# A change to a kernel

A Trainium2 kernel in raw Bass. Each change is traced through the code before it is run; then its result is given, and at the end why.

## The inputs

The reference program's inputs, by name, type and shape:

~~~text
L0_attn_x: float32 [4, 512, 128]
L0_attn_WQ: float32 [128, 128]
L0_attn_WK: float32 [128, 128]
L0_attn_WV: float32 [128, 128]
L0_attn_WO: float32 [128, 128]
L0_ffn_Wr: float32 [128, 8]
L0_ffn_W1: float32 [8, 128, 512]
L0_ffn_b1: float32 [8, 512]
L0_ffn_W2: float32 [8, 512, 128]
L0_ffn_b2: float32 [8, 128]
L1_attn_ln1_g: float32 [128]
L1_attn_ln1_b: float32 [128]
L1_attn_Wq: float32 [128, 1024]
L1_attn_bq: float32 [1024]
L1_attn_Wk: float32 [128, 1024]
L1_attn_bk: float32 [1024]
L1_attn_Wv: float32 [128, 1024]
L1_attn_bv: float32 [1024]
L1_attn_Wg: float32 [128, 1024]
L1_attn_bg: float32 [1024]
L1_attn_decay_logit: float32 [16]
L1_attn_Wo: float32 [1024, 128]
L1_attn_bo: float32 [128]
L1_attn_ln2_g: float32 [128]
L1_attn_ln2_b: float32 [128]
L1_attn_W1: float32 [128, 512]
L1_attn_b1: float32 [512]
L1_attn_W2: float32 [512, 128]
L1_attn_b2: float32 [128]
L1_ffn_w1_w: float32 [512, 128]
L1_ffn_w1_s: float32 [512]
L1_ffn_w2_w: float32 [512, 128]
L1_ffn_w2_s: float32 [512]
L1_ffn_h1_w: float32 [512, 512]
L1_ffn_h1_s: float32 [512]
L1_ffn_h2_w: float32 [512, 512]
L1_ffn_h2_s: float32 [512]
L1_ffn_w3_w: float32 [128, 512]
L1_ffn_w3_s: float32 [128]
~~~

## The kernel

This version passes the check below. Parts that the changes do not touch are left out, as marked.

~~~python
from contextlib import ExitStack
import concourse.bass as bass
from concourse import mybir
ALU = mybir.AluOpType
ACT = mybir.ActivationFunctionType
AXX = mybir.AxisListType.X
F32 = mybir.dt.float32
F32R = mybir.dt.float32r
BF16 = mybir.dt.bfloat16
U32 = mybir.dt.uint32
P = 128
NB = 4
TB = 4
SEQ = TB * P
NT = NB * TB
H = 16
DK = P // H
NG = 4
E = 8
TOPK = 2
CAP = int(NB * SEQ * 1.25 / E)
SLOTS = TOPK * CAP
ST = SLOTS // P
HALF = SLOTS // 2
FF = 4
LF = 8
EPS = 1e-5
DUMP = E * SLOTS
NEG = -1e30
NM = 2 * NG
MXU = (0, 1, 3, 5)
OU = (2, 4, 6, 7)
RSU = 1 + 2 * TB
N_CONST = 4 * P + 16 + 2 * NT + 8 + 3
TURN2_AT = 5
COLS = [("ln1_g", 1), ("ln1_b", 1), ("ln2_g", 1), ("ln2_b", 1), ("bq", LF), ("bk", LF), ("bv", LF), ("bg", LF),
        ("decay_logit", LF), ("b1", FF), ("w1_s", FF), ("w2_s", FF), ("h1_s", FF), ("h2_s", FF), ("eb1", E * FF)]
COL = {}
# ... lines 39 to 42 left out
N_COLS = _at
ROWS = ["bo", "b2", "w3_s"] + [f"eb2_{e}" for e in range(E)]
ROW = {n: i for i, n in enumerate(ROWS)}
def TURN(b):
    return b * 3 + 3 if isinstance(b, int) and b == NB - 1 else b * 3 + 4
def VAR(b):
    return b * 4 + 4 if isinstance(b, int) and b == NB - 1 else b * 4 + 6
def build(nc, d):
    ctx = ExitStack()
    with ctx:
        def sb(name, shape, dt=F32):
            return ctx.enter_context(nc.sbuf_tensor(name, shape, dt))
        def sem(name):
            return ctx.enter_context(nc.semaphore(name))
        ps = ctx.enter_context(nc.psum_tensor("ps", [P, 8, 512], F32))
        X = sb("X", [P, NT, P])
# ... lines 59 to 63 left out
        slot_base = const[:, 4 * P:4 * P + 16]
        dump_row = const[:, 4 * P + 16:4 * P + 16 + 2 * NT]
        iota8 = const[:, 4 * P + 16 + 2 * NT:4 * P + 24 + 2 * NT]
        c0 = 4 * P + 24 + 2 * NT
        q_part, k_part, k_one = const[:, c0:c0 + 1], const[:, c0 + 1:c0 + 2], const[:, c0 + 2:c0 + 3]
        identb = sb("identb", [P, P], BF16)
# ... lines 70 to 73 left out
        mhalf = sb("mhalf", [P, 4])
        decay = sb("decay", [P, LF])
        wq = sb("wq", [P, P])
        wk = sb("wk", [P, P])
        wv = sb("wv", [P, P])
        wo = sb("wo", [P, P])
        WQS = sb("WQS", [P, H, 4, DK])
        WKS = sb("WKS", [P, H, 4, DK])
        xnT = sb("xnT", [P, NB * SEQ])
        V = sb("V", [P, TB * H, 32])
        rq = sb("rq", [P, SEQ], F32R)
        rk = sb("rk", [P, SEQ], F32R)
        QS = sb("QS", [P, 2, SEQ], F32R)
        KS = sb("KS", [P, 2, SEQ], F32R)
        QM = sb("QM", [P, 2, SEQ], F32R)
        mx = sb("mx", [P, TB, 4])
        MX = sb("MX", [P, TB, 4, 32], F32R)
        PT = sb("PT", [P, 4, TB, SEQ])
        rden = sb("rden", [P, TB * 4])
        O = sb("O", [P, TB, P])
        VR = sb("VR", [P, NT, P])
        OG = sb("OG", [P, SEQ])
        OT = sb("OT", [P, SEQ])
        stats = sb("stats", [P, 4, 6])
        mv = sb("mv", [P, 4, 2])
        veps = sb("veps", [P, 4])
        rstd = sb("rstd", [P, 4])
        xn = sb("xn", [P, TB, P])
        wr = sb("wr", [P, E])
        xn2T = sb("xn2T", [P, SEQ])
        lg = sb("lg", [P, TB, E])
        top = sb("top", [P, TB, 8])
# ... lines 106 to 108 left out
        ohb = sb("ohb", [P, 8, 8], BF16)
        seen = sb("seen", [P, TB + 1, 16])
        seenb = sb("seenb", [P, TB, 16], BF16)
        rank = sb("rank", [P, 8, 8])
        sel = sb("sel", [P, 8, 8])
        keep = sb("keep", [P, 8])
        pos = sb("pos", [P, 8])
        pos2 = sb("pos2", [P, 8])
        posS = sb("posS", [P, 8], U32)
        posG = sb("posG", [P, 2 * NT], U32)
        dl = sb("dl", [P, TB])
        ex = sb("ex", [P, TB])
        w1t = sb("w1t", [P, TB])
        wts = sb("wts", [P, 2 * NT])
        zero = sb("zero", [P, 10 * P])
        W1 = sb("W1", [P, 2, FF * P])
        W2 = sb("W2", [P, 2, FF, P])
        XS = sb("XS", [P, 2, ST, P])
        XST = sb("XST", [P, 2, SLOTS])
        HT = sb("HT", [P, 2, FF, SLOTS])
        YS = zero[:, :].rearrange("p (s j n) -> p s j n", s=2, n=P)
        G = HT[:, :, :, :].rearrange("p s f n -> p (s f n)")[:, 0:2 * NT * P].rearrange("p (n c) -> p n c", c=P)
        lw = {n: sb("lw_" + n, [P, LF * P]) for n in ("Wq", "Wk", "Wv", "Wg")}
        lwo = sb("lwo", [P, LF, P])
        lw1 = sb("lw1", [P, FF * P])
        lw2 = sb("lw2", [P, FF, P])
        fw1 = sb("fw1", [P, FF * P])
        fw2 = sb("fw2", [P, FF * P])
        fh1 = sb("fh1", [P, FF, FF * P])
        fh2 = sb("fh2", [P, FF, FF * P])
        fw3 = sb("fw3", [P, FF, P])
        u = VR[:, 0 * TB:1 * TB, :]
        ubo = VR[:, 1 * TB:2 * TB, :]
        r = VR[:, 2 * TB:3 * TB, :]
        rx = VR[:, 3 * TB:4 * TB, :]
        aT = sb("aT", [P, SEQ])
        vs = xnT[:, 0:0 + 2 * SEQ].rearrange("p (a n) -> p a n", a=2)
        gs = xnT[:, 2 * SEQ:2 * SEQ + 2 * SEQ].rearrange("p (a n) -> p a n", a=2)
        Vflat = V[:, :, :].rearrange("p n k -> p (n k)")
        kv = OG[:, :]
        st = Vflat[:, 0:0 + 2 * SEQ].rearrange("p (a n) -> p a n", a=2)
        qg = Vflat[:, 2 * SEQ:2 * SEQ + 2 * SEQ].rearrange("p (a n) -> p a n", a=2)
        xp = O[:, :, :]
        aT2 = xn2T[:, :]
        sl = XST[:, :, 0:SEQ]
        oT = PT[:, 0:2, :, :].rearrange("p i j n -> p (i j) n")
        hA = PT[:, 2, :, :]
        hB = PT[:, 3, :, :]
        yo = sb("yo", [P, TB, P])
        xs_dram = nc.dram_tensor("xs_dram", [DUMP + TOPK * NB * SEQ, P], F32, kind="Internal").ap()
        ys_dram = nc.dram_tensor("ys_dram", [DUMP, P], F32, kind="Internal").ap()
        x_in = [sem(f"x_in{b}") for b in range(NB)]
        par_in = sem("par_in")
        w0_in = sem("w0_in")
        w1_in = sem("w1_in")
        setup = sem("setup")
        bfc = sem("bfc")
        dve0 = sem("dve0")
        var0, rs0, xn0, tp0, tc0, vp0, vc0 = (sem(n) for n in ("var0", "rs0", "xn0", "tp0", "tc0", "vp0", "vc0"))
        l0 = sem("l0")
        lA = sem("lA")
        rs_full, rs_free = sem("rs_full"), sem("rs_free")
        parts = sem("parts")
        mx_done = sem("mx_done")
        m_full, m_done = sem("m_full"), sem("m_done")
        ts_full, exp_done = sem("ts_full"), sem("exp_done")
        pv_done, v_ready = sem("pv_done"), sem("v_ready")
        varA, rsA, xnA = sem("varA"), sem("rsA"), sem("xnA")
        og_done, lT = sem("og_done"), sem("lT")
        e_full, e_done = sem("e_full"), sem("e_done")
        oh_done, dl_done, ex_done, pos_done = sem("oh_done"), sem("dl_done"), sem("ex_done"), sem("pos_done")
        zeroed, scattered = sem("zeroed"), sem("scattered")
        ew_in = [sem(f"ew_in{s}") for s in range(2)]
        xs_in = [sem(f"xs_in{s}") for s in range(2)]
        xt_full, xt_done = sem("xt_full"), sem("xt_done")
        h_full, h_done = sem("h_full"), sem("h_done")
        y_full, y_done = sem("y_full"), sem("y_done")
        ys_out = [sem(f"ys_out{s}") for s in range(2)]
        gathered, rows_here = sem("gathered"), sem("rows_here")
        lC = sem("lC")
        v_paced, g_paced = sem("v_paced"), sem("g_paced")
        varC, rsC, lnC = sem("varC"), sem("rsC"), sem("lnC")
        t_full, t_done = sem("t_full"), sem("t_done")
# ... lines 192 to 199 left out
        y_out, out_done = sem("y_out"), sem("out_done")
        bank = [ps[:, i, :] for i in range(8)]
        tp_bank = bank[7]
        def tiles(ap):
            return ap.rearrange("p (t n) -> p t n", n=P)
        block = ctx.enter_context(nc.Block())
        @block.sync
        def _(sp):
            x_v = d["x"].rearrange("(b t p) n -> b p t n", t=TB, p=P)
            for b in range(NB):
                sp.dma_start(X[:, b * TB:(b + 1) * TB, :], x_v[b]).then_inc(x_in[b], 16)
                if b == 0:
                    sp.dma_start(const[:, :], d["const"]).then_inc(par_in, 16)
                    sp.dma_start(cols[:, :], d["cols"]).then_inc(par_in, 16)
                    for t, n in ((wq, "WQ"), (wk, "WK"), (wv, "WV"), (wo, "WO"), (wr, "Wr")):
                        sp.dma_start(t[:, :], d[n]).then_inc(w0_in, 16)
            for i, n in enumerate(("bo", "b2", "w3_s")):
                sp.dma_start(rows[:, i, :], d[n].partition_broadcast(P)).then_inc(w1_in, 16)
            for e in range(E):
                sp.dma_start(rows[:, 3 + e, :], d["eb2"][e].partition_broadcast(P)).then_inc(w1_in, 16)
            sp.wait_ge(setup, 3)
            zv = xs_dram[0:DUMP, :].rearrange("(p r) n -> p (r n)", p=P)
            for i in range(4):
                sp.dma_start(zv[:, i * 10 * P:(i + 1) * 10 * P], zero[:, :]).then_inc(zeroed, 16)
            for n in ("Wq", "Wk", "Wv", "Wg"):
                sp.dma_start(lw[n][:, :], d[n]).then_inc(w1_in, 16)
            sp.dma_start(lwo[:, :, :], d["Wo"].rearrange("(f p) n -> p f n", p=P)).then_inc(w1_in, 16)
            for t, n in ((lw1, "W1"), (fw1, "w1_w"), (fw2, "w2_w")):
                sp.dma_start(t[:, :], d[n]).then_inc(w1_in, 16)
            for t, n in ((lw2, "W2"), (fh1, "h1_w"), (fh2, "h2_w"), (fw3, "w3_w")):
                sp.dma_start(t[:, :, :], d[n].rearrange("(f p) n -> p f n", p=P)).then_inc(w1_in, 16)
            with sp.Fori(0, E // 2) as it:
                for s in range(2):
                    x = it * 2 + s
                    sp.wait_ge(y_full, x + 1)
                    sp.dma_start(W1[:, s, :], d["eW1"][bass.ts(x, P), :]).then_inc(ew_in[s], 16)
                    sp.dma_start(W2[:, s, :, :], d["eW2"][bass.ts(x, FF * P), :]
                                 .rearrange("(f p) n -> p f n", p=P)).then_inc(ew_in[s], 16)
                    sp.wait_ge(scattered, 16 * TOPK * NT)
                    sp.wait_ge(xt_full, x + 1)
                    sp.dma_start(XS[:, s, :, :], xs_dram[bass.ts(x, SLOTS), :]
                                 .rearrange("(j p) n -> p j n", p=P)).then_inc(xs_in[s], 16)
            with sp.Fori(0, NB) as b:
                sp.wait_ge(y_out, b + 1)
                sp.dma_start(d["out"][bass.ts(b, SEQ), :].rearrange("(t p) n -> p t n", p=P),
                             yo[:, :, :]).then_inc(out_done, 16)
            sp.wait_ge(out_done, 16 * NB)
        @block.gpsimd
        def _(g):
            g.memset(zero[:, :], 0.0).then_inc(setup, 1)
            g.memset(mhalf[:, :], -0.5).then_inc(setup, 1)
            g.memset(V[:, :, :], 0.0).then_inc(setup, 1)
            g.memset(WQS[:, :, 3:4, :], 0.0).then_inc(setup, 1)
            g.memset(WKS[:, :, 3:4, :], 0.0).then_inc(setup, 1)
            g.memset(onesb[:, :], 1.0).then_inc(setup, 1)
            g.memset(seen[:, TB, :], 0.0).then_inc(setup, 1)
            g.wait_ge(w0_in, 80)
            for c in range(3):
                g.tensor_copy(WQS[:, :, c, :], wq[:, :].rearrange("p (h k) -> p h k", k=DK)).then_inc(setup, 1)
                g.tensor_copy(WKS[:, :, c, :], wk[:, :].rearrange("p (h k) -> p h k", k=DK)).then_inc(setup, 1)
            g.wait_ge(setup, 13)
            g.memset(V[:, :, DK:DK + 1], 1.0).then_inc(setup, 1)
            g.wait_ge(setup, 14)
            def rsqrt(seen_sem, done_sem, value):
                g.wait_ge(seen_sem, value)
                g.tensor_tensor(rstd[:, :], veps[:, :], mhalf[:, :], ALU.pow).then_inc(done_sem, 1)
            for b in range(NB):
                rsqrt(var0, rs0, b + 1)
            g.wait_ge(zeroed, 64)
            with g.Fori(0, NB) as b:
                rsqrt(varA, rsA, b + 1)
                g.wait_ge(pos_done, b + 1)
                g.sem_inc(g_paced, 1)
                for t in range(TB):
                    for k in range(TOPK):
                        g.indirect_dma_start(
                            out=xs_dram, out_offset=bass.IndirectOffsetOnAxis(ap=posS[:, 2 * t + k:2 * t + k + 1], axis=0),
                            in_=xn[:, t, :], in_offset=None).then_inc(scattered, 16)
            g.wait_ge(ys_out[0], 16 * E // 2)
            g.wait_ge(ys_out[1], 16 * E // 2)
            def gather(b):
                for i in range(2 * TB):
                    c = b * 2 * TB + i
                    g.indirect_dma_start(
                        out=G[:, c, :], out_offset=None, in_=ys_dram,
                        in_offset=bass.IndirectOffsetOnAxis(ap=posG[:, c:c + 1], axis=0)).then_inc(gathered, 16)
            def gather_end(b):
                g.wait_ge(gathered, 16 * 2 * TB * (b + 1))
                g.sem_inc(rows_here, 1)
            def add_bo(c):
                g.wait_ge(u_in, c + 1)
                g.tensor_tensor(ubo[:, :, :], u[:, :, :],
                                rows[:, ROW["bo"]:ROW["bo"] + 1, :].to_broadcast([P, TB, P]), ALU.add).then_inc(ubo_done, 1)
            def add_b2(c):
                g.wait_ge(rx_in, c + 1)
                g.tensor_tensor(rx[:, :, :], rx[:, :, :],
                                rows[:, ROW["b2"]:ROW["b2"] + 1, :].to_broadcast([P, TB, P]), ALU.add).then_inc(rx_done, 1)
            gather(0)
            gather_end(0)
            rsqrt(varC, rsC, 1)
            rsqrt(varC, rsC, 2)
            add_bo(0)
            gather(1)
            gather_end(1)
            rsqrt(varC, rsC, 3)
            rsqrt(varC, rsC, 4)
            gather(2)
            rsqrt(varC, rsC, 5)
            add_b2(0)
            add_bo(1)
# ... lines 310 to 312 left out
            def layer1(b, attn, prep):
                rsqrt(varC, rsC, VAR(b))
                if attn:
                    rsqrt(varC, rsC, VAR(b) + 1)
                    add_b2(b + 1)
                if prep:
                    rsqrt(varC, rsC, VAR(b) + 2)
                    rsqrt(varC, rsC, VAR(b) + 3)
                    add_bo(b + 2)
            with g.Fori(0, NB - 2) as b:
                layer1(b, True, True)
            layer1(NB - 2, True, False)
            layer1(NB - 1, False, False)
        @block.scalar
        def _(act):
            act.wait_ge(par_in, 32)
            act.activation(identb[:, :], const[:, 0:P], ACT.Copy).then_inc(bfc, 1)
            act.activation(maskb[:, :], const[:, P:2 * P], ACT.Copy).then_inc(bfc, 1)
            act.activation(maskTb[:, :], const[:, 2 * P:3 * P], ACT.Copy).then_inc(bfc, 1)
            act.activation(trib[:, :], tri_f, ACT.Copy).then_inc(bfc, 1)
            act.activation(decay[:, :], cols[:, COL["decay_logit"]:COL["decay_logit"] + LF], ACT.Sigmoid).then_inc(bfc, 1)
            act.wait_ge(setup, 14)
            for b in range(NB):
                act.wait_ge(tp0, b + 1)
                act.activation(xnT[:, b * SEQ:(b + 1) * SEQ], bank[b % 2], ACT.Copy).then_inc(tc0, 1)
                act.wait_ge(vp0, b + 1)
                act.activation(VR[:, b * TB:(b + 1) * TB, :], tiles(bank[2 + b % 2]), ACT.Copy).then_inc(vc0, 1)
            def round_parts(b, g):
                slot = (g * RSU) % 2
                act.wait_ge(rs_full, b * NG * RSU + g * RSU + 1)
                act.activation(rq[:, :], ps[:, 2 * slot, :], ACT.Identity).then_inc(parts, 1)
                act.activation(rk[:, :], ps[:, 2 * slot + 1, :], ACT.Identity, bias=k_one).then_inc(parts, 1)
            def gate_exp(tb):
                act.wait_ge(dl_done, tb + 1)
                act.activation(ex[:, :], dl[:, :], ACT.Exp).then_inc(ex_done, 1)
            def store_sums(b, g):
                act.wait_ge(pv_done, b * 2 * NG + 2 * g + 4)
                act.activation(OG[:, :], bank[6], ACT.Identity).then_inc(og_done, 1)
            def attention(b, tail, following):
                act.activation(V[:, :, 0:DK], VR[:, bass.ts(b, TB), :].rearrange("p t (h k) -> p (t h) k", k=DK),
                               ACT.Identity).then_inc(v_ready, 1)
                for g in range(NG):
                    if g < NG - 1:
                        round_parts(b, g + 1)
                    elif following:
                        round_parts(b + 1, 0)
                    for i in range(4):
                        hh = g * 4 + i
                        if i % 2 == 0:
                            act.wait_ge(pv_done, b * 2 * NG + hh // 2 + 1)
                        for j in range(TB):
                            n = hh * TB + j
                            act.wait_ge(ts_full, b * H * TB + n + 1)
                            act.activation(PT[:, i, j, j * P:SEQ], ps[:, 4 + n % 2, 0:SEQ - j * P], ACT.Exp,
                                           scale=float(DK) ** -0.5).then_inc(exp_done, 1)
                        if g and i == 1:
                            store_sums(b, g - 1)
                    if tail and g == 1:
                        gate_exp(b - 1)
                store_sums(b, NG - 1)
            act.wait_ge(vc0, NB)
            round_parts(0, 0)
            attention(0, False, True)
            with act.Fori(1, NB - 1) as b:
                attention(b, True, True)
            attention(NB - 1, True, False)
            gate_exp(NB - 1)
            with act.Fori(0, E // 2) as it:
                for s in range(2):
                    x = it * 2 + s
                    for f in range(FF):
                        act.wait_ge(h_full, x * FF + f + 1)
                        act.activation(HT[:, s, f, :].rearrange("p (a n) -> p a n", a=2),
                                       ps[:, 2 * (f % 2):2 * (f % 2) + 2, 0:HALF], ACT.Gelu,
                                       bias=cols[:, bass.ds(x * FF + (COL["eb1"] + f), 1)]).then_inc(h_done, 1)
                    act.wait_ge(y_done, x + 2)
                    act.dma_start(ys_dram[bass.ts(x, SLOTS), :].rearrange("(j p) n -> p j n", p=P),
                                  YS[:, s, :, :]).then_inc(ys_out[s], 16)
            def col(name, f=0):
                return cols[:, COL[name] + f:COL[name] + f + 1]
            def turned(n, dst, **kw):
                act.wait_ge(t_full, n)
                act.activation(dst, bank[4], ACT.Identity, **kw).then_inc(t_done, 1)
            def attn_in(n):
                turned(n, aT[:, :], scale=col("ln1_g"), bias=col("ln1_b"))
            def ffn_in(n):
                turned(n, aT2, scale=col("ln2_g"), bias=col("ln2_b"))
            def vg(c, f):
                if f >= 2:
                    act.wait_ge(k_done, c * LF + f - 1)
                    act.wait_ge(q_done, c * LF + f - 1)
                act.wait_ge(qkvg, c * 4 * LF + 4 * f + 1)
                act.activation(vs[:, f % 2, :], bank[0], ACT.Identity, bias=col("bv", f)).then_inc(v_done, 1)
                act.wait_ge(qkvg, c * 4 * LF + 4 * f + 3)
                act.activation(gs[:, f % 2, :], bank[2], ACT.Sigmoid, bias=col("bg", f)).then_inc(g_done, 1)
            def layer1(b, attn, prep):
                def hidden(n, dst, **kw):
                    act.wait_ge(hid_full, b * 12 + n + 1)
                    act.activation(dst, bank[6 + n % 2], ACT.Gelu, **kw).then_inc(hid_done, 1)
# ... lines 412 to 422 left out
                for f in range(FF):
                    act.wait_ge(a_full, b * 2 * FF + 2 * f + 1)
                    if f >= 2:
                        act.wait_ge(a_done, b * FF + f - 1)
                    act.activation(sl[:, f % 2, :], bank[f % 2], ACT.Silu, scale=col("w1_s", f)).then_inc(sl_done, 1)
                for f in range(FF):
                    hidden(4 + f, hB[:, f, :], scale=col("h1_s", f))
# ... lines 430 to 439 left out
            ffn_in(3)
            with act.Fori(0, NB - 2) as b:
                layer1(b, True, True)
            layer1(NB - 2, True, False)
            layer1(NB - 1, False, False)
        @block.vector
        def _(v):
            v.sem_inc(rs_free, 2)
            v.sem_inc(exp_done, 2)
            v.sem_inc(pv_done, 2)
            v.sem_inc(hid_done, 1)
            v.sem_inc(xt_done, 1)
            v.sem_inc(h_done, 2)
            v.sem_inc(y_done, 1)
            v.sem_inc(y_full, 2)
            v.sem_inc(xt_full, 2)
            class Order:
                def __init__(self, s, n, it):
                    self.s, self.n, self.it, self.k = s, n, it, 0
                def __call__(self, ins):
                    self.k += 1
                    ins.then_inc(self.s, 1)
                    v.wait_ge(self.s, self.it * self.n + self.k)
            def ln_stats(src, link, var_s):
                v.sem_inc(v_paced, 1)
                for t in range(TB):
                    ins = v.bn_stats(stats[:, t, :], src(t))
                link(ins)
                v.sem_inc(v_paced, 1)
                for t in range(TB):
                    ins = v.bn_aggr(mv[:, t, :], stats[:, t, :])
                link(ins)
                v.tensor_scalar(veps[:, :], mv[:, :, 1], EPS, None, ALU.add).then_inc(var_s, 1)
            def ln_apply(src, dst, rs_s, value, done):
                v.wait_ge(rs_s, value)
                for t in range(TB):
                    ins = v.tensor_scalar(dst(t), src(t), mv[:, t, 0:1], rstd[:, t:t + 1], ALU.subtract, ALU.mult)
                ins.then_inc(done, 1)
            def layernorm(src, dst, link, var_s, rs_s, value, done):
                ln_stats(src, link, var_s)
                ln_apply(src, dst, rs_s, value, done)
            o0 = Order(l0, 0, 0)
            for b in range(NB):
                v.wait_ge(x_in[b], 16)
                if b:
                    v.wait_ge(tp0, b)
                layernorm(lambda t: X[:, b * TB + t, :], lambda t: xn[:, t, :], o0, var0, rs0, b + 1, xn0)
            v.wait_ge(setup, 14)
            v.wait_ge(par_in, 32)
            v.memset(MX[:, :, :, :].bitcast(F32), 0.0).then_inc(l0, 1)
            v.wait_ge(l0, 2 * NB + 1)
            NLA = 2 * NG
            NLT = 22
            def make_parts(b, g):
                u0 = g * RSU
                slot = u0 % 2
                v.wait_ge(parts, b * 2 * NG + 2 * g + 2)
                v.scalar_tensor_tensor(out=QS[:, g % 2, :], in0=rq[:, :].bitcast(F32), scalar=q_part,
                                       in1=ps[:, 2 * slot, :], op0=ALU.mult, op1=ALU.add)
                v.scalar_tensor_tensor(out=KS[:, g % 2, :], in0=rk[:, :].bitcast(F32), scalar=k_part,
                                       in1=ps[:, 2 * slot + 1, :], op0=ALU.mult, op1=ALU.add).then_inc(rs_free, 1)
            def row_max(b, g, n):
                t, hp = n // 2, n % 2
                use = g * RSU + 1 + n
                slot = use % 2
                v.wait_ge(rs_full, b * NG * RSU + use + 1)
                v.tensor_reduce(mx[:, t, 2 * hp:2 * hp + 2], ps[:, 2 * slot:2 * slot + 2, 0:(t + 1) * P],
                                AXX, ALU.max).then_inc(rs_free, 1)
            def minus_max(b, g, link):
                v.wait_ge(rs_free, b * NG * RSU + (g + 1) * RSU + 2)
                link(v.tensor_scalar(MX[:, :, :, 24], mx[:, :, :], -1.0, None, ALU.mult))
                v.scalar_tensor_tensor(out=MX[:, :, :, 25], in0=mx[:, :, :], scalar=-1.0,
                                       in1=MX[:, :, :, 24].bitcast(F32), op0=ALU.mult,
                                       op1=ALU.subtract).then_inc(mx_done, 1)
            def add_max(b, g):
                v.wait_ge(m_full, b * NM + MXU[g] + 1)
                v.tensor_tensor(QM[:, g % 2, :], QS[:, g % 2, :].bitcast(F32), tp_bank, ALU.add).then_inc(m_done, 1)
            def attention(b, tail, following):
                link = Order(lA, NLA, b)
                def normalise(g):
                    v.wait_ge(m_full, b * NM + OU[g] + 1)
                    o = tp_bank.rearrange("p (t i k) -> p t i k", t=TB, i=4)
                    rd = rden[:, :].rearrange("p (t i) -> p t i", t=TB)
                    link(v.reciprocal(rd, o[:, :, :, DK]))
                    for t in range(TB):
                        ins = v.tensor_tensor(
                            O[:, t, g * 32:(g + 1) * 32].rearrange("p (i k) -> p i k", k=DK), o[:, t, :, 0:DK],
                            rd[:, t, :].rearrange("p (i a) -> p i a", a=1).to_broadcast([P, 4, DK]), ALU.mult)
                    ins.then_inc(m_done, 1)
                for g in range(NG):
                    minus_max(b, g, link)
                    add_max(b, g)
                    unit = (b, g + 1) if g < NG - 1 else (b + 1, 0) if following else None
                    if unit:
                        make_parts(*unit)
                    for n in range(8):
                        if unit:
                            row_max(*unit, n)
                        if n == 5 and g:
                            normalise(g - 1)
                        if tail and (g, n) in TAIL_AT:
                            tail(TAIL_AT[g, n])
                normalise(NG - 1)
                assert link.k == NLA, link.k
            TAIL_AT = {(0, 1): "turn", (0, 5): "stats", (0, 6): "norm", (1, 1): "turn2", (1, 5): "choose", (2, 1): "place"}
            def tail_of(b):
                link = Order(lT, NLT, b)
                def xt(t):
                    return X[:, bass.ds(b * TB + t, 1), :].rearrange("p a n -> p (a n)")
                def piece(name):
                    parts_of[name]()
                def turn():
                    v.wait_ge(e_full, b * 5 + 1)
                    v.tensor_copy(OT[:, :], tp_bank).then_inc(e_done, 1)
                def stats_():
                    v.wait_ge(e_full, b * 5 + 2)
                    xb = X[:, bass.ts(b, TB), :]
                    v.tensor_tensor(xb, tiles(tp_bank), xb, ALU.add).then_inc(e_done, 1)
                    v.wait_ge(e_done, b * 5 + 2)
                    ln_stats(xt, link, varA)
                def norm():
                    v.wait_ge(scattered, b * 16 * TOPK * TB)
                    ln_apply(xt, lambda t: xn[:, t, :], rsA, b + 1, xnA)
                def turn2():
                    v.wait_ge(e_full, b * 5 + 3)
                    v.tensor_copy(xn2T[:, :], tp_bank).then_inc(e_done, 1)
# ... lines 566 to 626 left out
            with v.Fori(0, E // 2) as it:
                for s in range(2):
                    x = it * 2 + s
                    v.wait_ge(xt_full, x + 3)
                    v.tensor_copy(XST[:, s, 0:512], bank[6])
                    v.tensor_copy(XST[:, s, 512:SLOTS], bank[7][:, 0:P]).then_inc(xt_done, 1)
                    v.wait_ge(y_full, x + 3)
                    v.wait_ge(ys_out[s], it * 16)
# ... lines 635 to 637 left out
            def prepare(c, ln, link):
                def tile_x(t):
                    return X[:, bass.ds(c * TB + t, 1), :].rearrange("p a n -> p (a n)")
                def combine():
                    v.wait_ge(rows_here, c + 1)
                    for k in range(2):
                        for t in range(TB):
                            xt = tile_x(t)
                            gt = G[:, bass.ds(c * 2 * TB + (2 * t + k), 1), :].rearrange("p a n -> p (a n)")
                            wt = wts[:, bass.ds(c * 2 * TB + (2 * t + k), 1)]
                            ins = v.scalar_tensor_tensor(out=xt, in0=gt, scalar=wt, in1=xt, op0=ALU.mult, op1=ALU.add)
                        link(ins)
                def stats1():
                    ln_stats(tile_x, link, varC)
                def apply1(first=isinstance(c, int) and c == 0):
                    if not first:
                        v.wait_ge(ubo_done, c)
                    ln_apply(tile_x, lambda t: u[:, t, :], rsC, ln + 1, u_in)
                def stats2():
                    v.wait_ge(u_in, c + 1)
                    ln_stats(lambda t: u[:, t, :], link, varC)
                def apply2():
                    ln_apply(lambda t: u[:, t, :], lambda t: xp[:, t, :], rsC, ln + 2, lnC)
# ... lines 661 to 677 left out
            def residual(c, row, ln, link):
                v.wait_ge(row_full, row)
                v.wait_ge(ubo_done, c + 1)
                v.tensor_tensor(r[:, :, :], tiles(bank[5]), ubo[:, :, :], ALU.add).then_inc(row_done, 1)
                v.wait_ge(row_done, row)
                ln_stats(lambda t: r[:, t, :], link, varC)
                v.tensor_tensor(rx[:, :, :], r[:, :, :], X[:, bass.ts(c, TB), :], ALU.add).then_inc(rx_in, 1)
                ln_apply(lambda t: r[:, t, :], lambda t: xn[:, t, :], rsC, ln + 1, lnC)
            def layer1(b, attn, prep, link):
                xb = X[:, bass.ts(b, TB), :]
                def tile_x(t):
                    return X[:, bass.ds(b * TB + t, 1), :].rearrange("p a n -> p (a n)")
                def second():
                    v.wait_ge(row_full, b * 3 + 2)
                    v.wait_ge(rx_done, b + 1)
                    v.tensor_tensor(xb, tiles(bank[5]), rx[:, :, :], ALU.add).then_inc(row_done, 1)
                    v.wait_ge(row_done, b * 3 + 2)
                    ln_stats(tile_x, link, varC)
                def second_apply():
                    ln_apply(tile_x, lambda t: xn[:, t, :], rsC, VAR(b), lnC)
# ... lines 698 to 707 left out
                for f in range(FF):
                    v.wait_ge(a_full, b * 2 * FF + 2 * f + 2)
                    v.wait_ge(sl_done, b * FF + f + 1)
                    v.scalar_tensor_tensor(out=hA[:, f, :], in0=bank[2 + f % 2],
                                           scalar=cols[:, COL["w2_s"] + f:COL["w2_s"] + f + 1],
                                           in1=sl[:, f % 2, :], op0=ALU.mult, op1=ALU.mult).then_inc(a_done, 1)
                if attn:
                    residual(b + 1, b * 3 + 3, VAR(b), link)
                if prep:
                    for piece in prepare(b + 2, VAR(b) + 1, link):
                        piece()
                v.wait_ge(row_full, b * 3 + (4 if attn else 3))
                v.wait_ge(out_done, b * 16)
                v.tensor_tensor(yo[:, :, :], tiles(bank[5]),
                                rows[:, ROW["w3_s"]:ROW["w3_s"] + 1, :].to_broadcast([P, TB, P]),
                                ALU.mult).then_inc(row_done, 1)
                v.wait_ge(row_done, b * 3 + (4 if attn else 3))
                v.tensor_tensor(yo[:, :, :], yo[:, :, :], xb, ALU.add).then_inc(y_out, 1)
            link = Order(lP, 0, 0)
# ... lines 727 to 729 left out
            for f in range(LF):
                attend(0, f, link)
                if f >= 2 and pieces:
                    pieces.pop(0)()
            residual(0, 1, 4, link)
            NLC = LF + 2 + 2 + 2 + 4
            with v.Fori(0, NB - 2) as b:
                link = Order(lC, NLC, b)
                layer1(b, True, True, link)
                assert link.k == NLC, link.k
            link = Order(lE, 0, 0)
            layer1(NB - 2, True, False, link)
            layer1(NB - 1, False, False, link)
        @block.tensor
        def _(pe):
            pe.wait_ge(par_in, 32)
            pe.wait_ge(w0_in, 80)
            for b in range(NB):
                pe.wait_ge(xn0, b + 1)
                if b >= 2:
                    pe.wait_ge(tc0, b - 1)
                for t in range(TB):
                    mm = pe.transpose(bank[b % 2][:, t * P:(t + 1) * P], xn[:, t, :], ident)
                mm.then_inc(tp0, 1)
                pe.wait_ge(tc0, b + 1)
                if b >= 2:
                    pe.wait_ge(vc0, b - 1)
                for t in range(TB):
                    c = (b * TB + t) * P
                    mm = pe.matmul(bank[2 + b % 2][:, t * P:(t + 1) * P], xnT[:, c:c + P], wv[:, :], start=True, stop=True)
                mm.then_inc(vp0, 1)
            pe.wait_ge(setup, 14)
            pe.wait_ge(bfc, 4)
            pe.wait_ge(vc0, NB)
            def tail_of(b):
                def piece(name):
                    if name == "turn":
                        for t in range(TB):
                            mm = pe.transpose(tp_bank[:, t * P:(t + 1) * P], O[:, t, :], ident)
                    elif name == "wo":
                        pe.wait_ge(e_done, b * 5 + 1)
                        for t in range(TB):
                            mm = pe.matmul(tp_bank[:, t * P:(t + 1) * P], OT[:, t * P:(t + 1) * P], wo[:, :],
                                           start=True, stop=True)
                    elif name == "turn2":
                        pe.wait_ge(xnA, b + 1)
                        for t in range(TB):
                            mm = pe.transpose(tp_bank[:, t * P:(t + 1) * P], xn[:, t, :], ident)
                    elif name == "logits":
                        pe.wait_ge(e_done, b * 5 + 3)
                        for t in range(TB):
                            mm = pe.matmul(tp_bank[:, t * E:(t + 1) * E], xn2T[:, t * P:(t + 1) * P], wr[:, :],
                                           start=True, stop=True)
                    else:
                        pe.wait_ge(oh_done, b + 1)
                        pe.wait_ge(e_done, b * 5 + 4)
                        for t in range(TB):
                            c = slice(t * 16, (t + 1) * 16)
                            pe.matmul(tp_bank[:, c], trib[:, :], ohb[:, 2 * t:2 * t + 2, :].rearrange("p k e -> p (k e)"),
                                      start=True, stop=False)
                            mm = pe.matmul(tp_bank[:, c], onesb[:, :], seenb[:, t, :], start=False, stop=True)
                    mm.then_inc(e_full, 1)
                return piece
            def slot_of(b, use):
                pe.wait_ge(rs_free, b * NG * RSU + use + 1)
                return use % 2
            def project(b, g):
                s = slot_of(b, g * RSU)
                x = xnT[:, bass.ts(b, SEQ)]
                pe.matmul(ps[:, 2 * s, :], WQS[:, 4 * g:4 * g + 4, :, :].rearrange("p h c k -> p (h c k)"), x,
                          start=True, stop=True)
                pe.matmul(ps[:, 2 * s + 1, :], WKS[:, 4 * g:4 * g + 4, :, :].rearrange("p h c k -> p (h c k)"), x,
                          start=True, stop=True).then_inc(rs_full, 1)
            def row_scores(b, g, n):
                t, hp = n // 2, n % 2
                s = slot_of(b, g * RSU + 1 + n)
                if n == 0:
                    pe.wait_ge(rs_free, b * NG * RSU + g * RSU + 3)
                for a in range(2):
                    i = 2 * hp + a
                    pe.matmul(ps[:, 2 * s + a, 0:(t + 1) * P], QS[32 * i:32 * i + 32, g % 2, t * P:(t + 1) * P],
                              KS[32 * i:32 * i + 32, g % 2, 0:(t + 1) * P], start=True, stop=False)
                    mm = pe.matmul(ps[:, 2 * s + a, t * P:(t + 1) * P], identb[:, :], maskb[:, :],
                                   start=False, stop=True)
                mm.then_inc(rs_full, 1)
            def attention(b, tail, following):
                def claim(m, e):
                    pe.wait_ge(m_done, b * NM + m)
                    if tail:
                        pe.wait_ge(e_done, (b - 1) * 5 + e)
                def turn_max(g):
                    claim(MXU[g], (0, 2, 4, 5)[g])
                    pe.wait_ge(mx_done, b * NG + g + 1)
                    for t in range(TB):
                        mm = pe.transpose(tp_bank[:, t * P:(t + 1) * P],
                                          MX[:, t, :, :].rearrange("p i c -> p (i c)").bitcast(F32), ident)
                    mm.then_inc(m_full, 1)
                def key_scores(g, i, js):
                    for j in js:
                        n = (g * 4 + i) * TB + j
                        pe.wait_ge(exp_done, b * H * TB + n + 1)
                        pe.matmul(ps[:, 4 + n % 2, 0:SEQ - j * P], KS[32 * i:32 * i + 32, g % 2, j * P:(j + 1) * P],
                                  QM[32 * i:32 * i + 32, g % 2, j * P:SEQ], start=True, stop=False)
                        pe.matmul(ps[:, 4 + n % 2, 0:P], identb[:, :], maskTb[:, :],
                                  start=False, stop=True).then_inc(ts_full, 1)
                def values(g, p, js):
                    if 0 in js:
                        pe.wait_ge(exp_done, b * H * TB + (4 * g + 2 * p + 2) * TB + 2)
                        if p == 0:
                            pe.wait_ge(v_ready, b + 1)
                            pe.wait_ge(og_done, b * NG + g)
                    for j in js:
                        for i in (2 * p, 2 * p + 1):
                            mm = pe.matmul(bank[6][32 * i:32 * i + 32, j * P:SEQ], V[:, j * H + g * 4 + i, :],
                                           PT[:, i, j, j * P:SEQ], start=(j == 0), stop=(j == TB - 1),
                                           skip_group_check=True)
                    if TB - 1 in js:
                        mm.then_inc(pv_done, 1)
                def turn_out(g):
                    claim(OU[g], (3, 5, 5, 5)[g])
                    pe.wait_ge(og_done, b * NG + g + 1)
                    for t in range(TB):
                        mm = pe.transpose(tp_bank[:, t * P:(t + 1) * P], OG[:, t * P:(t + 1) * P], ident)
                    mm.then_inc(m_full, 1)
                def piece(m, e, name):
                    if tail:
                        claim(m, e)
                        tail(name)
                for g in range(NG):
                    unit = (b, g + 1) if g < NG - 1 else (b + 1, 0) if following else None
                    if unit:
                        project(*unit)
                    turn_max(g)
                    pe.wait_ge(m_done, b * NM + MXU[g] + 1)
                    for i in range(4):
                        before = (g, 0) if i >= 2 else (g - 1, 1) if g else None
                        if i == 1 and g < 3:
                            piece((1, 2, 4)[g], (0, 2, 4)[g], ("turn", "turn2", "ranks")[g])
                        if i == 3:
# ... lines 869 to 876 left out
                        if before:
                            values(*before, (0,) if i % 2 == 0 else (1, 2, 3))
                values(NG - 1, 1, range(TB))
                turn_out(NG - 1)
            project(0, 0)
            for n in range(8):
                row_scores(0, 0, n)
            attention(0, None, True)
            with pe.Fori(1, NB - 1) as b:
                attention(b, tail_of(b - 1), True)
# ... lines 887 to 918 left out
            def turn(n, src):
                pe.wait_ge(lnC, n)
                pe.wait_ge(t_done, n - 1)
                for t in range(TB):
                    mm = pe.transpose(bank[4][:, t * P:(t + 1) * P], src[:, t, :], ident)
                mm.then_inc(t_full, 1)
            def to_rows(row, src, w, n):
                pe.wait_ge(row_done, row - 1)
                for t in range(TB):
                    for f in range(n):
                        mm = pe.matmul(bank[5][:, t * P:(t + 1) * P], src[:, f, t * P:(t + 1) * P], w[:, f, :],
                                       start=(f == 0), stop=(f == n - 1))
                mm.then_inc(row_full, 1)
            def project1(c, f):
                for m, (n, done) in enumerate((("Wv", v_done), ("Wk", k_done), ("Wg", g_done), ("Wq", q_done))):
                    pe.wait_ge(done, c * LF + f)
                    pe.matmul(bank[m], lw[n][:, f * P:(f + 1) * P], aT[:, :], start=True, stop=True).then_inc(qkvg, 1)
            def layer1(b, attn, prep):
                def hidden(n, products):
                    pe.wait_ge(hid_done, b * 12 + n)
                    for i, (w, x) in enumerate(products):
                        mm = pe.matmul(bank[6 + n % 2], w, x, start=(i == 0), stop=(i == len(products) - 1))
                    mm.then_inc(hid_full, 1)
# ... lines 942 to 1004 left out
    at = 4 * P
# ... lines 1006 to 1020 left out
def kernel(**inputs):
# ... lines 1022 to 1044 left out
    d = {k[3:]: nc.dram_tensor(k, v.shape, mybir.dt.from_np(v.dtype), kind="ExternalInput").ap() for k, v in arrays.items()}
    d["out"] = nc.dram_tensor("out_dram", (NT * P, P), F32, kind="ExternalOutput").ap()
# ... lines 1047 to 1050 left out
~~~

## The check

Each version is built for the chip and then run in the instruction-level simulator with its race detector on. The run must end, and the outputs must be finite and agree with the reference within bounds. A version can fail by a data race, a semaphore race, a deadlock, NaN or inf, wrong values, a read of memory that it has not written, or a refusal by the build. The simulator fills memory that was never written with NaN and refuses most reads of bytes that still belong to an earlier tile.

## Change 1, to the kernel above

~~~diff
--- before.py
+++ after.py
@@ -86,6 +86,7 @@
         QS = sb("QS", [P, 2, SEQ], F32R)
         KS = sb("KS", [P, 2, SEQ], F32R)
         QM = sb("QM", [P, 2, SEQ], F32R)
+        KP = sb("KP", [P, 2, 4, SEQ], F32R)
         mx = sb("mx", [P, TB, 4])
         MX = sb("MX", [P, TB, 4, 32], F32R)
         PT = sb("PT", [P, 4, TB, SEQ])
@@ -121,13 +122,16 @@
         w1t = sb("w1t", [P, TB])
         wts = sb("wts", [P, 2 * NT])
         zero = sb("zero", [P, 10 * P])
-        W1 = sb("W1", [P, 2, FF * P])
-        W2 = sb("W2", [P, 2, FF, P])
-        XS = sb("XS", [P, 2, ST, P])
-        XST = sb("XST", [P, 2, SLOTS])
+        PTflat = PT[:, :, :, :].rearrange("p i j n -> p (i j n)")
+        _w, _x = 2 * FF * P, 2 * SLOTS
+        W1 = PTflat[:, 0:_w].rearrange("p (s n) -> p s n", s=2)
+        W2 = PTflat[:, _w:2 * _w].rearrange("p (s f n) -> p s f n", s=2, f=FF)
+        XS = PTflat[:, 2 * _w:2 * _w + _x].rearrange("p (s j n) -> p s j n", s=2, j=ST)
+        XST = PTflat[:, 2 * _w + _x:2 * _w + 2 * _x].rearrange("p (s n) -> p s n", s=2)
         HT = sb("HT", [P, 2, FF, SLOTS])
+        HTflat = HT[:, :, :, :].rearrange("p s f n -> p (s f n)")
         YS = zero[:, :].rearrange("p (s j n) -> p s j n", s=2, n=P)
-        G = HT[:, :, :, :].rearrange("p s f n -> p (s f n)")[:, 0:2 * NT * P].rearrange("p (n c) -> p n c", c=P)
+        G = HTflat[:, 0:2 * NT * P].rearrange("p (n c) -> p n c", c=P)
         lw = {n: sb("lw_" + n, [P, LF * P]) for n in ("Wq", "Wk", "Wv", "Wg")}
         lwo = sb("lwo", [P, LF, P])
         lw1 = sb("lw1", [P, FF * P])
@@ -150,7 +154,7 @@
         qg = Vflat[:, 2 * SEQ:2 * SEQ + 2 * SEQ].rearrange("p (a n) -> p a n", a=2)
         xp = O[:, :, :]
         aT2 = xn2T[:, :]
-        sl = XST[:, :, 0:SEQ]
+        sl = HTflat[:, 2 * NT * P:2 * NT * P + 2 * SEQ].rearrange("p (a n) -> p a n", a=2)
         oT = PT[:, 0:2, :, :].rearrange("p i j n -> p (i j) n")
         hA = PT[:, 2, :, :]
         hB = PT[:, 3, :, :]
@@ -169,6 +173,7 @@
         lA = sem("lA")
         rs_full, rs_free = sem("rs_full"), sem("rs_free")
         parts = sem("parts")
+        padded = sem("padded")
         mx_done = sem("mx_done")
         m_full, m_done = sem("m_full"), sem("m_done")
         ts_full, exp_done = sem("ts_full"), sem("exp_done")
@@ -231,6 +236,7 @@
             with sp.Fori(0, E // 2) as it:
                 for s in range(2):
                     x = it * 2 + s
+                    sp.wait_ge(pv_done, NB * 2 * NG + 2)
                     sp.wait_ge(y_full, x + 1)
                     sp.dma_start(W1[:, s, :], d["eW1"][bass.ts(x, P), :]).then_inc(ew_in[s], 16)
                     sp.dma_start(W2[:, s, :, :], d["eW2"][bass.ts(x, FF * P), :]
@@ -259,22 +265,51 @@
                 g.tensor_copy(WKS[:, :, c, :], wk[:, :].rearrange("p (h k) -> p h k", k=DK)).then_inc(setup, 1)
             g.wait_ge(setup, 13)
             g.memset(V[:, :, DK:DK + 1], 1.0).then_inc(setup, 1)
-            g.wait_ge(setup, 14)
+            for i in range(8):
+                ins = g.tensor_copy(KP[:, i // 4, i % 4, :], zero[:, 0:SEQ])
+            ins.then_inc(setup, 1)
+            g.wait_ge(setup, 15)
             def rsqrt(seen_sem, done_sem, value):
                 g.wait_ge(seen_sem, value)
                 g.tensor_tensor(rstd[:, :], veps[:, :], mhalf[:, :], ALU.pow).then_inc(done_sem, 1)
             for b in range(NB):
                 rsqrt(var0, rs0, b + 1)
-            g.wait_ge(zeroed, 64)
-            with g.Fori(0, NB) as b:
-                rsqrt(varA, rsA, b + 1)
+            def pad(b, grp):
+                g.wait_ge(rs_free, b * NG * RSU + grp * RSU + 3)
+                if not (isinstance(b, int) and b == 0 and grp == 0):
+                    g.wait_ge(ts_full, b * H * TB + (grp - 1) * 4 * TB)
+                g.sem_inc(g_paced, 1)
+                for i in range(4):
+                    q = slice(32 * i, 32 * i + 32)
+                    ins = g.tensor_copy(KP[q, grp % 2, i, :], KS[q, grp % 2, :])
+                ins.then_inc(padded, 1)
+            def scatter(b, pads):
                 g.wait_ge(pos_done, b + 1)
+                g.wait_ge(padded, pads)
                 g.sem_inc(g_paced, 1)
                 for t in range(TB):
                     for k in range(TOPK):
                         g.indirect_dma_start(
                             out=xs_dram, out_offset=bass.IndirectOffsetOnAxis(ap=posS[:, 2 * t + k:2 * t + k + 1], axis=0),
                             in_=xn[:, t, :], in_offset=None).then_inc(scattered, 16)
+            def attention(b, tail, following):
+                pad(b, 1)
+                if tail:
+                    rsqrt(varA, rsA, b)
+                pad(b, 2)
+                pad(b, 3)
+                if tail:
+                    scatter(b - 1, b * NG + NG)
+                if following:
+                    pad(b + 1, 0)
+            pad(0, 0)
+            attention(0, False, True)
+            g.wait_ge(zeroed, 64)
+            with g.Fori(1, NB - 1) as b:
+                attention(b, True, True)
+            attention(NB - 1, True, False)
+            rsqrt(varA, rsA, NB)
+            scatter(NB - 1, NB * NG)
             g.wait_ge(ys_out[0], 16 * E // 2)
             g.wait_ge(ys_out[1], 16 * E // 2)
             def gather(b):
@@ -331,7 +366,7 @@
             act.activation(maskTb[:, :], const[:, 2 * P:3 * P], ACT.Copy).then_inc(bfc, 1)
             act.activation(trib[:, :], tri_f, ACT.Copy).then_inc(bfc, 1)
             act.activation(decay[:, :], cols[:, COL["decay_logit"]:COL["decay_logit"] + LF], ACT.Sigmoid).then_inc(bfc, 1)
-            act.wait_ge(setup, 14)
+            act.wait_ge(setup, 15)
             for b in range(NB):
                 act.wait_ge(tp0, b + 1)
                 act.activation(xnT[:, b * SEQ:(b + 1) * SEQ], bank[b % 2], ACT.Copy).then_inc(tc0, 1)
@@ -484,7 +519,7 @@
                 if b:
                     v.wait_ge(tp0, b)
                 layernorm(lambda t: X[:, b * TB + t, :], lambda t: xn[:, t, :], o0, var0, rs0, b + 1, xn0)
-            v.wait_ge(setup, 14)
+            v.wait_ge(setup, 15)
             v.wait_ge(par_in, 32)
             v.memset(MX[:, :, :, :].bitcast(F32), 0.0).then_inc(l0, 1)
             v.wait_ge(l0, 2 * NB + 1)
@@ -758,7 +793,7 @@
                     c = (b * TB + t) * P
                     mm = pe.matmul(bank[2 + b % 2][:, t * P:(t + 1) * P], xnT[:, c:c + P], wv[:, :], start=True, stop=True)
                 mm.then_inc(vp0, 1)
-            pe.wait_ge(setup, 14)
+            pe.wait_ge(setup, 15)
             pe.wait_ge(bfc, 4)
             pe.wait_ge(vc0, NB)
             def tail_of(b):
@@ -805,10 +840,16 @@
                 s = slot_of(b, g * RSU + 1 + n)
                 if n == 0:
                     pe.wait_ge(rs_free, b * NG * RSU + g * RSU + 3)
+                if n == 2:
+                    pe.wait_ge(padded, b * NG + g + 1)
                 for a in range(2):
                     i = 2 * hp + a
-                    pe.matmul(ps[:, 2 * s + a, 0:(t + 1) * P], QS[32 * i:32 * i + 32, g % 2, t * P:(t + 1) * P],
-                              KS[32 * i:32 * i + 32, g % 2, 0:(t + 1) * P], start=True, stop=False)
+                    if n < 2:
+                        pe.matmul(ps[:, 2 * s + a, 0:(t + 1) * P], QS[32 * i:32 * i + 32, g % 2, t * P:(t + 1) * P],
+                                  KS[32 * i:32 * i + 32, g % 2, 0:(t + 1) * P], start=True, stop=False)
+                    else:
+                        pe.matmul(ps[:, 2 * s + a, 0:(t + 1) * P], QS[:, g % 2, t * P:(t + 1) * P],
+                                  KP[:, g % 2, i, 0:(t + 1) * P], start=True, stop=False)
                     mm = pe.matmul(ps[:, 2 * s + a, t * P:(t + 1) * P], identb[:, :], maskb[:, :],
                                    start=False, stop=True)
                 mm.then_inc(rs_full, 1)
@@ -828,8 +869,8 @@
                     for j in js:
                         n = (g * 4 + i) * TB + j
                         pe.wait_ge(exp_done, b * H * TB + n + 1)
-                        pe.matmul(ps[:, 4 + n % 2, 0:SEQ - j * P], KS[32 * i:32 * i + 32, g % 2, j * P:(j + 1) * P],
-                                  QM[32 * i:32 * i + 32, g % 2, j * P:SEQ], start=True, stop=False)
+                        pe.matmul(ps[:, 4 + n % 2, 0:SEQ - j * P], KP[:, g % 2, i, j * P:(j + 1) * P],
+                                  QM[:, g % 2, j * P:SEQ], start=True, stop=False)
                         pe.matmul(ps[:, 4 + n % 2, 0:P], identb[:, :], maskTb[:, :],
                                   start=False, stop=True).then_inc(ts_full, 1)
                 def values(g, p, js):
~~~

### Trace

1. The diff in order.
 - New SBUF `KP` [P,2,4,SEQ] F32R.
 - `W1`, `W2`, `XS`, `XST` become views of `PT`; `sl` moves from `XST` to the end of `HT`.
 - New semaphore `padded`.
 - SP: `wait_ge(pv_done, NB * 2 * NG + 2)` before the expert loads.
 - Pool: eight zero copies into `KP`, `setup` reaches 15, new `pad` and `scatter`, `rsqrt(varA…)` reordered, `zeroed` wait moved.
 - ACT, DVE, PE: `setup` waits 14 -> 15.
 - PE: `row_scores` for n>=2 and `key_scores` contract over 128 partitions with `KP`.

2. Space and view bounds. `KP` adds 2*4*512*4 = 16384 bytes per partition. The four removed tensors held 4096+4096+5120+5120 = 18432, so the total falls. CAP=320, SLOTS=640, ST=5; `_w`=1024, `_x`=1280. The views end at element 2*1024+2*1280 = 4608 of PT's 8192. `sl` covers 4096..5120 of `HT`, which holds 2*4*640 = 5120; `G` covers 0..4096. Disjoint and in bounds.

3. Can an expert load overwrite `PT` while attention still reads it? `v.sem_inc(pv_done, 2)` starts it at 2. `values` increments when `TB - 1 in js`: two per group, 8 per block, 32 in all. The SP wait is 34, the last value. Each `values` pair waits `exp_done >= ...(4g+2p+2)*TB+2`; with the seed of 2 that covers all eight exps of the pair. ACT's writes therefore precede PE's reads, which precede SP's loads. `XST` is written by DVE only after `xt_full`, which stems from transposes of `XS`, hence later still. Ordered.

4. Can phase C write `oT`, `hA` or `sl` over expert data? `oT` is elements 0..4096 and `hA` starts at 4096, so both overlap the new views. On ACT, `act.wait_ge(y_done, x + 2)` for x=7 means DVE evacuated the last expert, after PE's last `y` matmul; PE matmuls complete in program order, as the Trainium skill's TensorE page states, so reads of `W1`, `W2`, `XST` and `HT` are over before ACT leaves the loop. DVE reaches phase C through `rows_here`, which follows the gathers, which follow `ys_out`. `attend` is partly left out, but either writer sits behind those waits.

5. Initialisation. Seven memsets plus six copies give 13, the `V` memset 14, the last zero copy 15. `wait_ge(setup, 13)` already covers `zero`, so the copies read written bytes. SP only reads `zero` at that time. All of `KP` is written before Pool passes 15. DVE's first layer norms run before its `setup` wait and need `rs0`, which Pool produces after its own setup; Pool's setup needs only `w0_in`. No cycle here.

6. `pad` values. With u = 4b+grp, `rs_free` is 2+9u+1 after `make_parts(u)`, exactly the wait 9u+3. The increment hangs on the `KS` write. `ts_full` wait is 16(u-1): u=1 gives 0, u=2 gives 16 (unit 0 finished), u=4 via `pad(1,0)` gives 64-16 = 48 (units 0..2), u=15 gives 224 (units 0..13). That is the previous user of `KP[:, u%2]`, unit u-2, whose row scores also came earlier on PE. Overwriting is safe.

7. Does `padded` on the fourth copy cover the other three? Each copy touches another quadrant and hence other Q7 cores. The Trainium skill's GPSIMD page says a core starts the next instruction when its own share is done, but an instruction completes only when all eight cores signal, idle ones by a dummy request. Core 0 reaches the fourth copy after finishing the first, so the last completion covers all. Each core also reads and writes only its own partitions.

8. New reader of `KS`: can `make_parts(u+2)` overwrite it before `pad(u)` has read it? DVE runs `row_max(u, n)` for n>=2 first; those wait `rs_full`, raised by row scores that PE issued after `pe.wait_ge(padded, u+1)`. That chain closes it. `key_scores(u)` has no `padded` wait, but PE passed it in `row_scores(u,2)`, unit 0 included, since those run before `attention(0…)`.

9. Deadlock, Pool order in block b: pad 1, rsqrt, pad 2, pad 3, scatter, pad of the next block's group 0.
 - Pad 1 needs `make_parts(b,1)` and `ts_full` 64b; neither depends on the tail.
 - rsqrt needs the DVE "stats" at (0,5); row maxima n<=5 need pad 1, already issued. "norm" at (0,6) then gets `rsA`; its value is (b-1)+1 = b, matching. It also waits for scatters up to block b-2, which Pool issued in block b-1.
 - Pad 2 needs `make_parts(b,2)` in g=1 and key scores of group 0, which PE issued in g=0.
 - Pad 3 comes in g=2 and precedes `scatter`, which waits `pos_done` from "place" at (2,1). "place" precedes g=3, where pad(b+1,0) is needed.
 - `scatter(b-1, 4b+4)`: pads 0..4b+3 make exactly 4b+4. The last call waits 16, the total.
 The exact interleave in lines 869 to 876 and parts of `choose` and `place` are left out.

10. Order of zeroing and scatter. `zeroed` is now awaited after `attention(0, False, True)`, which has no scatter. The first scatter is in block 1. No scatter precedes the zero fill.

11. Values and operands. `KP[:, s, i]` is nonzero only in quadrant i, so the 128-row sum equals the old 32-row one provided `QS` and `QM` are finite everywhere. `make_parts` writes all 128 rows of `QS` and `KS`; `WQS` fills c=0..3 wholly; `MX` is memset and columns 24, 25 are set, so `QM` is finite in every row. Stationary [128,128] and moving at most 512 columns fit one bank. Both operands stay F32R, and Pool touches SBUF only. The group still begins with `start=True` and the mask matmul adds.

12. Weighing. No fault was found. The riskiest new access is Pool's read and write in `pad`, against PE's earlier `KP` reads and DVE's later `KS` write; `g.wait_ge(ts_full, b * H * TB + (grp - 1) * 4 * TB)` and `pe.wait_ge(padded, b * NG + g + 1)` close it. The `PT` reuse is closed by the `pv_done` wait of 34. What remains is the unseen interleave and the builder's treatment of Pool-written F32R operands. The version is expected to pass.

Verdict before the run: it passes the check (chance of passing: 84 in 100).

### Result

The version failed with a data race.

~~~text
RaceCondition: Serialization hazard (Pool instruction with Q7 core 2 reading SBUF partitions 32-47 then Pool instruction with Q7 core 0 reading SBUF partitions 32-47): the earlier instruction completes at semaphore $142 >= 128 and engine Pool has only waited for $142 >= 0 when the current instruction issues; two Q7 cores both reading, or both writing, the same 16 SBUF partitions at the same time can corrupt data and hang the Pool engine (seen on trn2 hardware). Make the Pool engine wait for the earlier instruction's completion before it issues the current one.
Earlier instruction:
I-316 :  PL DMACopy out=[dt.float32@xs_dram_set:[[128, 9216], [1, 128]]] in=[dt.float32@xn_set+384:[[512, 128], [1, 128]], dt.uint32@posS_set+7:[[8, 128], [1, 1]], R[Pool_last_index_314]] queue=qPoolDynamic mode=Copy oob_is_err=True cce_op=AluOpType.bypass single_packet=False ant_dge_precooked=False  update:S[scattered]+=16
Current instruction:
I-335 :  PL TensorCopy out=[dt.float32r@KP_set+131584:[[4096, 32], [1, 512]]] in=[dt.float32r@KS_set+32768:[[1024, 32], [1, 512]]] 
~~~

## Trying a fix

The earlier instruction, I-316, is the scatter DMA reading `posS` at offset 7: t=3, k=1, the eighth DMA of `scatter(0, ...)`, so its completion count is 8*16 = 128. The current one, I-335, writes `KP` at 131584 = 32*4096 + 512, the i=1 copy of `pad(b + 1, 0)`, b=1. Its cores count from partition 32, so core 0 reads partitions 32-47, where core 2 reads for the DMA. `pad` waits on `rs_free` and `ts_full`, never on `scattered`. The new `pad(b + 1, 0)` after `scatter` set this off. A repair must await all scatter increments before that pad; the end of `scatter` serves every call. Elsewhere, the rsqrt before `pad(b, 2)` is ordered through "norm" and `make_parts`, and `pad(b, 1)` before that rsqrt through `padded`, row scores and "stats".

~~~diff
--- before.py
+++ after.py
@@ -293,4 +293,5 @@
                             out=xs_dram, out_offset=bass.IndirectOffsetOnAxis(ap=posS[:, 2 * t + k:2 * t + k + 1], axis=0),
                             in_=xn[:, t, :], in_offset=None).then_inc(scattered, 16)
+                g.wait_ge(scattered, (b + 1) * 16 * TOPK * TB)
             def attention(b, tail, following):
                 pad(b, 1)
~~~

After scatter of block b the count is 128(b+1), and only Pool issues these DMAs, so the wait ends with all of them complete and every later increment ordered after it. `pad(b + 1, 0)` then starts with no scatter in flight. The DMAs wait for nothing the pad supplies, so no cycle arises. The last scatter waits for 512, its total. The remaining risk is a second fault in the reused `PT` and `HT` views or in the left-out lines. Chance of passing: 85 in 100.

The patched version passed the check.

The run confirms that the wait at the end of `scatter` removes the race and that no further fault shows in the check; the patched version was not run on a chip. It cures the fault and gives up the overlap of the scatter DMAs with `pad(b + 1, 0)`. After `scatter(NB - 2, ...)` only a full-width `rsqrt` follows, so that wait is more order than needed; after `scatter(NB - 1, ...)` the `ys_out` waits already imply it.

## Why change 1 failed

The kernel before the change had the same DMAs, but a full-width `rsqrt` followed them, so each core kept its partitions. A chip can be harmed too: the message reports corruption and a Pool hang seen on trn2. This kernel on a chip: not run.

The trace in hindsight. Step 7 went wrong. It says "Each copy touches another quadrant and hence other Q7 cores" and "Each core also reads and writes only its own partitions". That applied the start-0 map to operands starting at 32, 64 and 96. Each 32-partition copy uses cores 0 and 1, so a full-width Pool instruction beside it assigns partitions 32-47 to another core. The step's conclusion that `padded` covers all four copies still holds.

Step 9 wrote out the order "scatter, pad of the next block's group 0" but tested it only for deadlock. The printed `g.wait_ge(padded, pads)` guards pad to scatter; nothing in the failing version guards scatter to the pad that directly follows it. That asymmetry showed the gap. Step 12 then ranked `pad` against PE and DVE and not against its Pool neighbours.

To carry over. When a change adds or moves a Pool compute instruction whose operands start at a nonzero partition, renumber the cores from that start. Where a Pool instruction or an indirect DMA issued by Pool on either side puts another core on the same 16 partitions, both reading or both writing, check that the later one is issued only after Pool has waited, directly or through another engine, for the earlier one to complete, or after an explicit drain of Pool.
